# A change to a kernel

A Trainium2 kernel in raw Bass. Each change is traced through the code before it is run; then its result is given, and at the end why.

## The inputs

From the reference program:

~~~python
kernel_name = 'mk_decoder_postln_d1_seqx_r4_9ef18f'
~~~

The reference program's inputs, by name, type and shape:

~~~text
x: float32 [16, 128, 256]
ctx_1024: float32 [16, 128, 256]
L0_attn_wq_lin: float32 [256, 256]
L0_attn_bq_lin: float32 [256]
L0_attn_wk_lin: float32 [256, 256]
L0_attn_bk_lin: float32 [256]
L0_attn_wv_lin: float32 [256, 256]
L0_attn_bv_lin: float32 [256]
L0_attn_wq_loc: float32 [256, 256]
L0_attn_bq_loc: float32 [256]
L0_attn_wk_loc: float32 [256, 256]
L0_attn_bk_loc: float32 [256]
L0_attn_wv_loc: float32 [256, 256]
L0_attn_bv_loc: float32 [256]
L0_attn_wo: float32 [256, 256]
L0_attn_bo: float32 [256]
L0_attn_wg1: float32 [768, 256]
L0_attn_bg1: float32 [256]
L0_attn_wg2: float32 [256, 256]
L0_attn_bg2: float32 [256]
L0_attn_rel_bias: float32 [129, 16]
L0_attn_ln_g: float32 [256]
L0_attn_ln_b: float32 [256]
L0_xattn_Wq: float32 [256, 256]
L0_xattn_Wk: float32 [256, 256]
L0_xattn_Wv: float32 [256, 256]
L0_xattn_Wo: float32 [256, 256]
L0_ffn_router_weight: float32 [32, 256]
L0_ffn_router_bias: float32 [32]
L0_ffn_gate_w: float32 [32, 128, 256]
L0_ffn_up_w: float32 [32, 128, 256]
L0_ffn_down_w: float32 [32, 256, 128]
L0_ffn_shared_gate_w: float32 [256, 256]
L0_ffn_shared_up_w: float32 [256, 256]
L0_ffn_shared_down_w: float32 [256, 256]
~~~

## The kernel

This version passes the check below. Parts that the changes do not touch are left out, as marked.

~~~python
from contextlib import ExitStack
import concourse.bass as bass
import numpy as np
from concourse import mybir
F32 = mybir.dt.float32
F16 = mybir.dt.float16
ALU = mybir.AluOpType
ACT = mybir.ActivationFunctionType
AX_X = mybir.AxisListType.X
U32 = mybir.dt.uint32
P = 128
D = 256
KT = D // P
NB = 16
NH = 16
HD = D // NH
HALF = 32
NG = 4
GH = NH // NG
LN_EPS = 1e-5
NE = 32
NGRP = 4
EG = NE // NGRP
TOPK = 4
EI = 128
EW = 6 * EI
# ... lines 27 to 31 left out
QK_SCALE = float(HD) ** -0.5
NEG = -1e30
# ... lines 34 to 37 left out
C_XQ, C_XK, C_XV, C_XO = 0, 256, 512, 768
C_SG, C_SU, C_SD = 1024, 1280, 1536
C_RT, W2COLS = 1792, 1824
# ... lines 41 to 46 left out
def wait(eng, sem, value):
    if not isinstance(value, int) or value > 0:
        eng.wait_ge(sem, value)
# ... lines 50 to 54 left out
        for slot in range(unroll):
# ... lines 56 to 58 left out
def settle(eng, n, passed, sem, value):
    if not isinstance(n, int):
        eng.sem_inc(passed, 1)
        eng.wait_ge(sem, value)
def live(n, count=NB):
    return not isinstance(n, int) or 0 <= n < count
class Turns:
    def __init__(self, order, lags, reads, emptied):
        self.order, self.lags, self.reads, self.emptied = order, lags, reads, emptied
    def wait(self, pe, use, i):
        k = self.order.index(use)
        while True:
            k -= 3
            prev = self.order[k % len(self.order)]
            if prev is None:
                continue
            tile = i + k // len(self.order) - self.lags[prev]
            if not isinstance(tile, int) or 0 <= tile < NB:
                break
            if tile < -len(self.order):
                return
        pe.wait_ge(self.emptied[prev], self.reads.get(prev, 1) * (tile + 1))
def at(n):
    return bass.ds(n, 1)
def decoder_kernel(nc, x, ctx_t, wcat, vecs, rowvecs, rel_bias, consts, masks, experts, rbias_d, out, stop=9):
    es = ExitStack()
    with es:
# ... lines 86 to 91 left out
        banks = [es.enter_context(nc.psum_tensor(f"bank{i}", [P, 512], F32)) for i in range(8)]
        xs = sb("xs", [P, NB, D])
# ... lines 94 to 98 left out
        par = sb("par", [P, 2])
        vec = sb("vec", [P, NVEC])
        neghalf = sb("neghalf", [P, 1])
# ... lines 102 to 111 left out
        dve_passed, pool_passed = sem("dve_passed"), sem("pool_passed")
# ... lines 113 to 117 left out
        with ExitStack() as st:
# ... lines 119 to 200 left out
            with nc.Block() as block:
# ... lines 202 to 302 left out
                        def exps(g):
                            n, q = i - 2, p
                            if live(n):
                                act.wait_ge(sc_sub, NG * n + g + 1)
                                act.activation(sc[:, g], sc[:, g], ACT.Exp).then_inc(sc_exp, 1)
                        def pT_evac(g):
                            n, q = i - 2, p
                            if live(n):
                                act.wait_ge(pT_ps, NG * n + g + 1)
                                wait(act, pv_ps, NG * n + g - 1)
                                act.activation(pT[:, g % 2], pT_bank[g % 2][:].rearrange("p (h k) -> p h k", h=GH), ACT.Copy
                                               ).then_inc(pT_rd, 1)
# ... lines 315 to 525 left out
                def _(pe):
# ... lines 527 to 529 left out
                    def step(i, p, h):
# ... lines 531 to 537 left out
                        def scores(g):
                            if live(b):
                                pe.wait_ge(qlo_r, b + 1)
                                pe.wait_ge(klo_r, 2 * (b + 1))
                                wait(pe, sc_rd, NG * b + g - 1)
                                s = slice(32 * g, 32 * g + 32)
                                for m in range(KT):
                                    o = sc_bank[g % 2][:, m * 2 * P:(m + 1) * 2 * P]
                                    for t, (qq, kk) in enumerate(((q_hi, k_hi), (q_hi, k_lo), (q_lo, k_hi))):
                                        last = pe.matmul(o, qq[s, pb, m], kk[s, pb, m].rearrange("p b t -> p (b t)"),
                                                         start=t == 0, stop=t == 2)
                                last.then_inc(sc_ps, 1)
                        def transposed(g):
                            if live(b):
                                pe.wait_ge(sc_exp, NG * b + g + 1)
                                wait(pe, pT_rd, NG * b + g - 1)
                                for j in range(GH):
                                    last = pe.transpose(pT_bank[g % 2][:, j * P:(j + 1) * P], sc[:, g, j], ident[:])
                                last.then_inc(pT_ps, 1)
                        def weighted(g):
                            if live(b):
                                pe.wait_ge(pT_rd, NG * b + g + 1)
                                if g == 0:
                                    pe.wait_ge(emptied["PJ2"], b + 1)
                                    wait(pe, pv_rd, b)
                                for j, h in enumerate(group_heads(g)):
                                    last = pe.matmul(o_bank[:, h * (HD + 1):(h + 1) * (HD + 1)], pT[:, g % 2, j], vloc[:, pb, h],
                                                     start=True, stop=True)
                                last.then_inc(pv_ps, 1)
                        def token_major(u, col, width):
                            if live(a):
# ... lines 569 to 576 left out
                                last.then_inc(filled[u], 1)
                        def feature_major(u, col):
                            if live(a):
                                wait_turn(pe, u, i)
                                pe.wait_ge(hTlo_ready, a + 1)
                                for m in range(KT):
                                    t = 0
                                    for w, hp in ((w_hi, 0), (w_lo, 0), (w_hi, 1)):
                                        for k in range(KT):
                                            last = pe.matmul(bank_of[u][:, m * P:(m + 1) * P],
# ... lines 587 to 589 left out
                                last.then_inc(filled[u], 1)
                        scores(0)
                        scores(1)
                        if live(a):
                            wait_turn(pe, "T", i)
                            pe.wait_ge(xn_ready, a + 1)
                            for k in range(KT):
                                last = pe.transpose(bank_of["T"][:, k * P:(k + 1) * P], xn[:, pa, k * P:(k + 1) * P], ident[:])
                            last.then_inc(filled["T"], 1)
                        if live(c):
# ... lines 600 to 602 left out
                            for s in range(2):
                                for k in range(KT):
                                    last = pe.transpose(bank_of["T2"][:, (2 * s + k) * P:(2 * s + k + 1) * P],
                                                        lw[:, pc, s, k * P:(k + 1) * P], ident[:])
                            last.then_inc(filled["T2"], 1)
                        if live(d):
# ... lines 609 to 611 left out
                            for m_, w in ((mix_hi, w_hi), (mix_hi, w_lo), (mix_lo, w_hi)):
                                for k in range(KT):
                                    last = pe.matmul(bank_of["WO"][:, 0:D], m_[:, pd, k], w[:, k, C_WO:C_WO + D], start=t == 0, stop=t == 5)
                                    t += 1
                            last.then_inc(filled["WO"], 1)
                        if live(b):
                            pe.wait_ge(kq_ready, b + 1)
                            for k in range(KT):
                                wait_turn(pe, f"KV{k}", i)
                                pe.matmul(bank_of[f"KV{k}"][:, 0:D + 1], kq[:, pb, k * P:(k + 1) * P], vlin[:, pb], start=True, stop=True
                                          ).then_inc(filled[f"KV{k}"], 1)
                        transposed(0)
                        scores(2)
                        token_major("PJ1", C_KVLIN, 2 * D)
                        weighted(0)
                        transposed(1)
                        scores(3)
                        if live(c):
                            wait_turn(pe, "Z1", i)
                            pe.wait_ge(lwlo_r, c + 1)
                            for m in range(KT):
                                t = 0
                                for w, hp in ((w_hi, 0), (w_lo, 0), (w_hi, 1)):
                                    for k in range(6):
                                        lo = hp == 1
                                        if k < 4:
                                            act_ = (lwT_lo if lo else lwT_hi)[:, pc, k]
                                        else:
                                            act_ = (hT_lo if lo else hT_hi)[:, at(c), k - 4].rearrange("p a t -> p (a t)")
                                        col = C_WG1 + (k // 2) * D + m * P
                                        last = pe.matmul(bank_of["Z1"][:, m * P:(m + 1) * P], w[:, k % 2, col:col + P], act_,
                                                         start=t == 0, stop=t == 17)
                                        t += 1
                            last.then_inc(filled["Z1"], 1)
                        weighted(1)
# ... lines 647 to 649 left out
                        weighted(2)
# ... lines 651 to 653 left out
                        weighted(3)
                        if live(c):
                            wait_turn(pe, "Z2", i)
                            pe.wait_ge(z1lo_r, c + 1)
                            for m in range(KT):
                                t = 0
                                for w, z in ((w_hi, z1_hi), (w_lo, z1_hi), (w_hi, z1_lo)):
                                    for k in range(KT):
                                        last = pe.matmul(bank_of["Z2"][:, m * P:(m + 1) * P], w[:, k, C_WG2 + m * P:C_WG2 + (m + 1) * P],
                                                         z[:, pc, k], start=t == 0, stop=t == 5)
                                        t += 1
                            last.then_inc(filled["Z2"], 1)
                        if live(b):
                            wait_turn(pe, "NUM", i)
                            pe.wait_ge(emptied["KV1"], b + 1)
                            for k in range(KT):
                                last = pe.matmul(bank_of["NUM"][:, 0:D + 1], kq[:, pb, D + k * P:D + (k + 1) * P], kvs[:, pb, k],
                                                 start=k == 0, stop=k == 1)
                            last.then_inc(filled["NUM"], 1)
                    pipeline(pe, LAG, step)
        of_stage1 = stage_sems[lasting:]
        if stop >= 2:
            c = Shared()
            c.sem, c.banks, c.x_rows, c.y_rows = sem, banks, x_rows, y_rows
            c.xs, c.xT_hi_all, c.xT_lo_all, c.w_hi, c.w_lo = xs, hT_hi, hT_lo, w2_hi, w2_lo
            c.ident, c.par, c.neghalf = ident, par, neghalf
            c.tri, c.rbias = sb("tri", [P, P]), sb("rbias", [P, NE])
            c.ones = sb("ones", [P, P])
            c.we_hi, c.we_lo = sb("we_hi", [P, NE, EW], F16), sb("we_lo", [P, NE, EW], F16)
# ... lines 683 to 686 left out
            c.dve_passed, c.pool_passed = dve_passed, pool_passed
# ... lines 688 to 705 left out
def cross_attention(nc, c, ctx_t, experts, consts, rbias_d, out, stop):
    sem, banks, xs, w_hi, w_lo, ident, par, neghalf = c.sem, c.banks, c.xs, c.w_hi, c.w_lo, c.ident, c.par, c.neghalf
    ctx_tiles = ctx_t.rearrange("(k p) (b t) -> p k b t", p=P, t=P)
    shared = c
    with ExitStack() as st:
        def s2(name, shape, dt=F32):
            return st.enter_context(nc.sbuf_tensor(name, shape, dt))
        cst = s2("cst", [P, 2, KT, P])
        c_hi = s2("c_hi", [P, 2, KT, P], F16)
        c_lo = s2("c_lo", [P, 2, KT, P], F16)
        xcur = s2("xcur", [P, 2, D])
        xT_hi = s2("xT_hi", [P, 2, KT, P], F16)
        xT_lo = s2("xT_lo", [P, 2, KT, P], F16)
        xq_hi = s2("xq_hi", [P, 2, KT, P], F16)
        xq_lo = s2("xq_lo", [P, 2, KT, P], F16)
        xk_hi = s2("xk_hi", [P, 2, KT, 2, P], F16)
        xk_lo = s2("xk_lo", [P, 2, KT, 2, P], F16)
        xv = s2("xv", [P, 2, NH, HD + 1])
        scx = s2("scx", [P, NG, GH, P])
        mxx = s2("mxx", [P, NG, GH])
        pTx = s2("pTx", [P, 2, GH, P])
        rsx = s2("rsx", [P, 2, NH])
        ao = s2("ao", [P, 2, D])
        aT_hi = s2("aT_hi", [P, 2, KT, P], F16)
        aT_lo = s2("aT_lo", [P, 2, KT, P], F16)
        yx = s2("yx", [P, 2, D])
        xstats = s2("xstats", [P, 2, 6])
        xmv = s2("xmv", [P, 2, 2])
# ... lines 734 to 740 stand in the diff
        emptied = {u: sem(f"rd_{u}") for u in ORDER}
        wait_turn = Turns(ORDER, LAGS, {"XPK": 2}, emptied).wait
        east = s2("east", [P, 2, EW])
        x2c = s2("x2c", [P, 2, D])
        rt_e = s2("rt_e", [P, 2, NE])
        rt_e1 = s2("rt_e1", [P, 2, NE])
        score = s2("score", [P, 2, NE])
        sfc = s2("sfc", [P, 2, NE])
        g8 = s2("g8", [P, 2, NGRP, 8])
        gsum = s2("gsum", [P, 2, NGRP + 8])
        gtop = s2("gtop", [P, 2, 8])
        grep = s2("grep", [P, 2, 8])
        gout = s2("gout", [P, 2, NGRP + 8])
# ... lines 754 to 764 left out
        we_in = [sem(f"we_in{k}") for k in range(2)]
        rc_in = sem("rc_in")
        we_hi_done = sem("we_hi_done")
        x2c_ready, x2Thi_r = sem("x2c_ready"), sem("x2Thi_r")
        sel_r = sem("sel_r")
        route_step, pos_r = sem("route_step"), sem("pos_r")
        g8_part = sem("g8_part")
        ROUTE_STEPS, SEL_LINK = 18, 14
        chi_r, clo_r = sem("chi_r"), sem("clo_r")
        xThi_r, xcur_r = sem("xThi_r"), sem("xcur_r")
        xqhi_r = sem("xqhi_r")
        xkhi_r = sem("xkhi_r")
        xsc_ps, xmx_r, xsc_rd, xsc_exp = sem("xsc_ps"), sem("xmx_r"), sem("xsc_rd"), sem("xsc_exp")
        xpT_ps, xpT_rd = sem("xpT_ps"), sem("xpT_rd")
        xpv_ps, xpv_rec, xpv_rd = sem("xpv_ps"), sem("xpv_rec"), sem("xpv_rd")
        aThi_r = sem("aThi_r")
        xln_stat, xln_mv, xln_var, xln_rstd = sem("xln_stat"), sem("xln_mv"), sem("xln_var"), sem("xln_rstd")
        x2_ready = sem("x2_ready")
        x2_out = sem("x2_out")
        LAG = 8
        with nc.Block() as block:
            @block.sync
            def _(sp):
                sp.dma_start(shared.tri[:], consts[:, P:2 * P]).then_inc(rc_in, 16)
                sp.dma_start(shared.rbias[:], rbias_d.rearrange("(a n) -> a n", a=1).broadcast_to([P, NE])).then_inc(rc_in, 16)
                def step(i, p, h):
                    wait(sp, clo_r, i - 1)
                    sp.dma_start(cst[:, p], ctx_tiles[:, :, at(i)].rearrange("p k a t -> p k (a t)")).then_inc(ctx_in[p], 16)
                    for q in range(2):
                        wait(sp, shared.we_lo_done, i * 2 + q - 1)
                        sp.dma_start(east[:, q], experts[:, at(i * 2 + q)].rearrange("p a w -> p (a w)")).then_inc(we_in[q], 16)
                pipeline(sp, 0, step)
                if stop == 2:
                    sp.wait_ge(x2_ready, NB)
                    sp.dma_start(out.rearrange("b p d -> p b d"), xs[:]).then_inc(x2_out, 16)
                    sp.wait_ge(x2_out, 16)
            @block.gpsimd
            def _(pool):
                for t, v in ((xv[:, :, :, HD:HD + 1], 1.0), (shared.ones[:], 1.0), (gsum[:, :, NGRP:], PAD),
                             (grep[:], PAD), (cand[:, :, NE:], PAD), (crep[:], PAD), (shared.count[:], 0.0)):
                    pool.memset(t, v).then_inc(ones_set, 1)
                def step(i, p, h):
                    n = i
# ... lines 808 to 813 stand in the diff
                            pool.wait_ge(we_hi_done, 2 * n + k + 1)
# ... lines 815 to 867 stand in the diff
                        wait(act, xsc_ps, NG * (n - 1))
# ... lines 869 to 885 stand in the diff
                        act.activation(shared.xT_hi_all[:, at(n)].rearrange("p a k t -> p (a k t)"), bank_of["T3"][:, 0:D], ACT.Copy
# ... lines 887 to 896 stand in the diff
                dve.wait_ge(rc_in, 32)
                dve.wait_ge(ones_set, 7)
                def step(i, p, h):
                    def soft(g):
                        n = i - 2
                        if live(n):
                            ps = sc_bank[g % 2][:].rearrange("p (h k) -> p h k", h=GH)
                            dve.wait_ge(xsc_ps, NG * n + g + 1)
                            wait(dve, xsc_rd, NG * (n - 1) + g + 1)
                            dve.reduce_max(mxx[:, g], ps, AX_X).then_inc(xmx_r, 1)
                            dve.wait_ge(xmx_r, NG * n + g + 1)
                            wait(dve, xpT_ps, NG * (n - 1) + g + 1)
# ... lines 909 to 914 stand in the diff
                        flat = "p a e -> p (a e)"
                        dve.wait_ge(filled["CN"], n + 1)
                        dve.tensor_tensor(shared.pos[:, one].rearrange(flat), bank_of["CN"][:, 0:NE], shared.count[:], ALU.add).then_inc(pos_r, 1)
                        dve.wait_ge(pos_r, n + 1)
                        dve.tensor_tensor(shared.count[:], bank_of["CN"][:, NE:2 * NE], shared.count[:], ALU.add).then_inc(emptied["CN"], 1)
                        dve.wait_ge(emptied["CN"], n + 1)
                    n = i
                    if live(n):
# ... lines 923 to 941 stand in the diff
                        dve.wait_ge(emptied["LG"], n + 1)
                        link(dve.tensor_scalar(rt_e1[:, q], rt_e[:, q], 1.0, None, ALU.add))
                        link(dve.reciprocal(score[:, q], rt_e1[:, q]))
                        link(dve.tensor_tensor(sfc[:, q], score[:, q], shared.rbias[:], ALU.add))
                        for g in range(NGRP):
                            settle(dve, n if g == 0 else 0, shared.dve_passed, rc_in, 32)
                            last = dve.max(g8[:, q, g], sfc[:, q, g * EG:(g + 1) * EG])
                            if g < NGRP - 1:
                                last.then_inc(g8_part, 1)
                        link(last)
                        dve.wait_ge(g8_part, (NGRP - 1) * (n + 1))
                        link(dve.tensor_tensor(gsum[:, q, 0:NGRP], g8[:, q, :, 0], g8[:, q, :, 1], ALU.add))
                        settle(dve, n, shared.dve_passed, rc_in, 32)
                        link(dve.max(gtop[:, q], gsum[:, q]))
                        link(dve.tensor_copy(grep[:, q, 0:2], gtop[:, q, 0:2]))
                        settle(dve, n, shared.dve_passed, rc_in, 32)
                        link(dve.match_replace(gout[:, q], grep[:, q], gsum[:, q], TAKEN))
                        link(dve.tensor_scalar(gmask[:, q], gout[:, q, 0:NGRP], TAKEN, None, ALU.is_equal))
                        link(dve.tensor_tensor(cand[:, q, 0:NE].rearrange("p (g e) -> p g e", g=NGRP),
                                               sfc[:, q].rearrange("p (g e) -> p g e", g=NGRP),
                                               gmask[:, q].unsqueeze(2).to_broadcast([P, NGRP, EG]), ALU.mult))
                        settle(dve, n, shared.dve_passed, rc_in, 32)
                        link(dve.max(ctop[:, q], cand[:, q]))
                        link(dve.tensor_copy(crep[:, q, 0:TOPK], ctop[:, q, 0:TOPK]))
                        settle(dve, n, shared.dve_passed, rc_in, 32)
                        link(dve.match_replace(cout[:, q], crep[:, q], cand[:, q], TAKEN))
                        wait(dve, filled["CN"], n - 1)
                        link(dve.tensor_scalar(selc[:, q], cout[:, q, 0:NE], TAKEN, None, ALU.is_equal))
                        dve.tensor_copy(shared.sel[:, at(n)].rearrange("p a e -> p (a e)"), selc[:, q]).then_inc(sel_r, 1)
                        link(dve.scalar_tensor_tensor(wraw[:, q], cout[:, q, 0:NE], TAKEN, score[:, q], ALU.is_equal, ALU.mult,
                                                      accum_out=wsum[:, q]))
                        link(dve.tensor_scalar(wsum[:, q], wsum[:, q], 1e-20, None, ALU.add))
                        link(dve.reciprocal(winv[:, q], wsum[:, q]))
# ... lines 975 to 1031 stand in the diff
                pe.wait_ge(ones_set, 7)
                pe.wait_ge(rc_in, 32)
                def step(i, p, h):
                    n, a, b, c, d = i, i - 1, i - 2, i - 3, i - 4
                    pa, pb, pc, pd = 1 - p, p, 1 - p, p
                    def scores(g):
                        if live(b):
                            pe.wait_ge(emptied["XPQ"], b + 1)
                            pe.wait_ge(emptied["XPK"], 2 * (b + 1))
                            wait(pe, xsc_rd, NG * b + g - 1)
                            s = slice(32 * g, 32 * g + 32)
                            for m in range(KT):
                                o = sc_bank[g % 2][:, m * 2 * P:(m + 1) * 2 * P]
                                for t, (qq, kk) in enumerate(((xq_hi, xk_hi), (xq_hi, xk_lo), (xq_lo, xk_hi))):
                                    last = pe.matmul(o, qq[s, pb, m], kk[s, pb, m].rearrange("p b t -> p (b t)"),
# ... lines 1047 to 1066 stand in the diff
                        for m in range(tiles):
                            t = 0
                            for x_, y_ in ((0, 0), (0, 1), (1, 0)):
                                for k in range(KT):
                                    last = pe.matmul(bank_of[u][:, m * width:(m + 1) * width], lhs(x_, k, m), rhs(y_, k, m),
                                                     start=t == 0, stop=t == 5)
# ... lines 1073 to 1133 stand in the diff
                        pe.matmul(bank_of["CN"][:, 0:NE], shared.tri[:], selc[:, p], start=True, stop=True)
                        pe.matmul(bank_of["CN"][:, NE:2 * NE], shared.ones[:], selc[:, p], start=True, stop=True
                                  ).then_inc(filled["CN"], 1)
                pipeline(pe, LAG, step)
def expert_layer(nc, c, consts, out):
    sem, banks, xs, W, ident, neghalf = c.sem, c.banks, c.xs, (c.w_hi, c.w_lo), c.ident, c.neghalf
    X = (c.xT_hi_all, c.xT_lo_all)
    E = (c.we_hi, c.we_lo)
    CT = 2
    NCH = NB // CT
    CW = CT * P
    U = 4
    LAG3 = 6
# ... lines 1147 to 1150 left out
    with ExitStack() as st:
# ... lines 1152 to 1160 left out
        after = s3("after", [P, NE])
# ... lines 1162 to 1213 left out
        with nc.Block() as block:
            @block.sync
            def _(sp):
# ... lines 1217 to 1228 left out
                def final(i, p, h):
                    sp.wait_ge(fin_r, i + 1)
                    sp.dma_start(out[at(i)].rearrange("a p d -> p (a d)"), fin[:, p]).then_inc(sent[p], 16)
# ... lines 1232 to 1235 left out
            def _(pool):
# ... lines 1237 to 1247 left out
                for n in range(NB + 1):
# ... lines 1249 to 1254 left out
                    if n > 0:
# ... lines 1256 to 1258 left out
                        pool.tensor_tensor(frstd[:, m % 2], fvar[:, m % 2], neghalf[:], ALU.pow).then_inc(f_rstd, 1)
            @block.scalar
            def _(act):
                for n in range(0, NB, SPLIT):
                    act.activation(xhl[:, n:n + SPLIT, 0], xs[:, n:n + SPLIT], ACT.Copy).then_inc(xhi_r, 1)
                act.activation(ident16[:], ident[:], ACT.Copy).then_inc(id16_r, 1)
                def shared_chunk(i, p, h):
                    n = i
                    if live(n, NCH):
# ... lines 1268 to 1272 left out
                        act.activation(sh_hi[:, p], shid[:, p], ACT.Copy).then_inc(shhi_r, 1)
                pipeline(act, 2, shared_chunk, NCH)
                def tile(i, s, h):
                    n, q = i - 4, s
                    if live(n, NT):
                        act.wait_ge(eh_r, n + 1)
                        wait(act, dn_ps, n - U + 1)
                        act.activation(eh_hi[:, q], eh[:, q], ACT.Copy).then_inc(ehhi_r, 1)
# ... lines 1281 to 1286 left out
                    if live(n, NT):
                        act.wait_ge(dn_ps, n + 1)
                        wait(act, stored[q], 16 * (h + (s - 6) // U))
                        act.activation(yo[:, q], DN_BANK[q % 2][:, 0:D], ACT.Copy).then_inc(yo_r, 1)
                pipeline(act, LAG3, tile, NT, U)
            @block.vector
            def _(dve):
# ... lines 1294 to 1318 left out
                dve.tensor_scalar(y_ix[:], y8[:, :, 0:TOPK], -1.0, None, ALU.add).then_inc(y_ix_ready, 1)
# ... lines 1320 to 1395 left out
                def products(o, lhs, rhs, tiles, width):
                    for m in range(tiles):
                        t = 0
                        for x_, y_ in ((0, 0), (0, 1), (1, 0)):
                            for k in range(KT):
                                done = pe.matmul(o[:, m * width:(m + 1) * width], lhs(x_, k, m), rhs(y_, k, m),
                                                 start=t == 0, stop=t == 5)
                                t += 1
                    return done
# ... lines 1405 to 1468 left out
def host_arrays(a):
    L, X, F = "L0_attn_", "L0_xattn_", "L0_ffn_"
# ... lines 1471 to 1494 left out
~~~

## The check

Each version is built for the chip and then run in the instruction-level simulator with its race detector on. The run must end, and the outputs must be finite and agree with the reference within bounds. A version can fail by a data race, a semaphore race, a deadlock, NaN or inf, wrong values, a read of memory that it has not written, or a refusal by the build. The simulator fills memory that was never written with NaN and refuses most reads of bytes that still belong to an earlier tile.

## Change 1, to the kernel above

~~~diff
--- before.py
+++ after.py
@@ -734,7 +734,7 @@
         xvar = s2("xvar", [P, 2, 1])
         xrstd = s2("xrstd", [P, 2, 1])
         sc_bank, pT_bank, o_bank, turn = banks[0:2], banks[2:4], banks[4], banks[5:8]
-        ORDER = ["XT", "XT2", "XWO", "LG", "XPK", "XPQ", "XPV", "T3", "CN"]
+        ORDER = ["XT", "LG", "XWO", "XPK", "XPQ", "XPV", "XT2", "T3", "CN"]
         LAGS = {"XT": 0, "XT2": 3, "XWO": 4, "XPK": 1, "XPQ": 1, "XPV": 1, "LG": 6, "T3": 5, "CN": 6}
         bank_of = {u: turn[k % 3] for k, u in enumerate(ORDER)}
         filled = {u: sem(f"ps_{u}") for u in ORDER}
@@ -808,6 +808,13 @@
                     if live(n):
                         wait(pool, filled["XT"], n - 1)
                         pool.tensor_copy(xcur[:, p], xs[:, at(n)].rearrange("p a d -> p (a d)")).then_inc(xcur_r, 1)
+                    n, q = i - 4, p
+                    if live(n):
+                        wait(pool, xln_var, n + 1)
+                        wait(pool, x2c_ready, n - 1)
+                        pool.tensor_tensor(xrstd[:, q], xvar[:, q], neghalf[:], ALU.pow).then_inc(xln_rstd, 1)
+                        pool.wait_ge(x2c_ready, n + 1)
+                        pool.tensor_copy(xs[:, at(n)].rearrange("p a d -> p (a d)"), x2c[:, q]).then_inc(x2_ready, 1)
                     n = i
                     if live(n):
                         for k in range(2):
@@ -815,53 +822,43 @@
                             pool.tensor_tensor(shared.we_lo[:, at(n * 2 + k)].rearrange("p a w -> p (a w)"), east[:, k],
                                                shared.we_hi[:, at(n * 2 + k)].rearrange("p a w -> p (a w)"), ALU.subtract
                                                ).then_inc(shared.we_lo_done, 1)
-                    n, q = i - 4, p
-                    if live(n):
-                        wait(pool, xln_var, n + 1)
-                        wait(pool, x2c_ready, n - 1)
-                        pool.tensor_tensor(xrstd[:, q], xvar[:, q], neghalf[:], ALU.pow).then_inc(xln_rstd, 1)
-                        pool.wait_ge(x2c_ready, n + 1)
-                        pool.tensor_copy(xs[:, at(n)].rearrange("p a d -> p (a d)"), x2c[:, q]).then_inc(x2_ready, 1)
                 pipeline(pool, LAG, step)
             @block.scalar
             def _(act):
                 def step(i, p, h):
                     def exps(g):
-                        n, q = i - 2, p
+                        n = i - 2
                         if live(n):
                             act.wait_ge(xsc_rd, NG * n + g + 1)
                             act.activation(scx[:, g], scx[:, g], ACT.Exp).then_inc(xsc_exp, 1)
-                    def pT_evac(g):
-                        n, q = i - 2, p
+                    def probabilities(g):
+                        n = i - 2 if g < NG // 2 else i - 3
                         if live(n):
                             act.wait_ge(xpT_ps, NG * n + g + 1)
                             wait(act, xpv_ps, NG * n + g - 1)
                             act.activation(pTx[:, g % 2], pT_bank[g % 2][:].rearrange("p (h k) -> p h k", h=GH), ACT.Copy
                                            ).then_inc(xpT_rd, 1)
+                    exps(0)
+                    n = i
+                    if live(n):
+                        act.wait_ge(filled["XT"], n + 1)
+                        wait(act, filled["XPQ"], n - 1)
+                        act.activation(xT_hi[:, p], bank_of["XT"][:, 0:D].rearrange("p (k t) -> p k t", k=KT), ACT.Copy).then_inc(xThi_r, 1)
+                    probabilities(2)
+                    exps(1)
+                    probabilities(3)
+                    n, q = i - 6, p
+                    if live(n):
+                        act.wait_ge(filled["LG"], n + 1)
+                        wait(act, route_step, ROUTE_STEPS * (n - 2) + 1)
+                        act.activation(rt_e[:, q], bank_of["LG"][:, 0:NE], ACT.Exp, scale=-1.0).then_inc(emptied["LG"], 1)
                     n = i
                     if live(n):
                         wait(act, filled["XPV"], n - 1)
                         act.wait_ge(ctx_in[p], 16 * (h + 1))
                         act.activation(c_hi[:, p], cst[:, p], ACT.Copy).then_inc(chi_r, 1)
-                    exps(0)
-                    if live(n):
-                        act.wait_ge(filled["XT"], n + 1)
-                        wait(act, filled["XPQ"], n - 1)
-                        act.activation(xT_hi[:, p], bank_of["XT"][:, 0:D].rearrange("p (k t) -> p k t", k=KT), ACT.Copy).then_inc(xThi_r, 1)
-                    exps(1)
-                    n, q = i - 3, 1 - p
-                    if live(n):
-                        act.wait_ge(filled["XT2"], n + 1)
-                        wait(act, filled["XWO"], n - 1)
-                        act.activation(aT_hi[:, q], bank_of["XT2"][:, 0:D].rearrange("p (k t) -> p k t", k=KT), ACT.Copy).then_inc(aThi_r, 1)
-                    pT_evac(0)
-                    n, q = i - 6, p
-                    if live(n):
-                        act.wait_ge(filled["LG"], n + 1)
-                        wait(act, route_step, ROUTE_STEPS * (n - 2) + 1)
-                        act.activation(rt_e[:, q], bank_of["LG"][:, 0:NE], ACT.Exp, scale=-1.0).then_inc(emptied["LG"], 1)
-                    exps(2)
-                    pT_evac(1)
+                        act.wait_ge(we_in[0], 16 * (n + 1))
+                        act.activation(shared.we_hi[:, at(n * 2)].rearrange("p a w -> p (a w)"), east[:, 0], ACT.Copy).then_inc(we_hi_done, 1)
                     n, q = i - 1, 1 - p
                     if live(n):
                         act.wait_ge(filled["XPK"], n + 1)
@@ -869,17 +866,24 @@
                         for b in range(2):
                             act.activation(xk_hi[:, q, :, b], bank_of["XPK"][:, 0:D].rearrange("p (k t) -> p k t", k=KT), ACT.Copy,
                                            scale=par[:, b:b + 1]).then_inc(xkhi_r, 1)
-                    exps(3)
-                    pT_evac(2)
+                    exps(2)
+                    probabilities(0)
                     if live(n):
                         act.wait_ge(filled["XPQ"], n + 1)
                         act.activation(xq_hi[:, q], bank_of["XPQ"][:, 0:D].rearrange("p (k t) -> p k t", k=KT), ACT.Copy,
                                        scale=QK_SCALE).then_inc(xqhi_r, 1)
+                    exps(3)
+                    probabilities(1)
+                    if live(n):
                         act.wait_ge(filled["XPV"], n + 1)
                         wait(act, xpv_ps, NG * (n - 1))
                         act.activation(xv[:, q, :, 0:HD], bank_of["XPV"][:, 0:D].rearrange("p (h d) -> p h d", h=NH), ACT.Copy
                                        ).then_inc(emptied["XPV"], 1)
-                    pT_evac(3)
+                    n, q = i - 3, 1 - p
+                    if live(n):
+                        act.wait_ge(filled["XT2"], n + 1)
+                        wait(act, filled["XWO"], n - 1)
+                        act.activation(aT_hi[:, q], bank_of["XT2"][:, 0:D].rearrange("p (k t) -> p k t", k=KT), ACT.Copy).then_inc(aThi_r, 1)
                     n = i - 5
                     if live(n):
                         act.wait_ge(filled["T3"], n + 1)
@@ -887,10 +891,8 @@
                                        ).then_inc(x2Thi_r, 1)
                     n = i
                     if live(n):
-                        for k in range(2):
-                            act.wait_ge(we_in[k], 16 * (n + 1))
-                            act.activation(shared.we_hi[:, at(n * 2 + k)].rearrange("p a w -> p (a w)"), east[:, k], ACT.Copy
-                                           ).then_inc(we_hi_done, 1)
+                        act.wait_ge(we_in[1], 16 * (n + 1))
+                        act.activation(shared.we_hi[:, at(n * 2 + 1)].rearrange("p a w -> p (a w)"), east[:, 1], ACT.Copy).then_inc(we_hi_done, 1)
                 pipeline(act, LAG, step)
             @block.vector
             def _(dve):
@@ -909,6 +911,39 @@
                             dve.tensor_tensor(scx[:, g], ps, mxx[:, g].unsqueeze(2).to_broadcast([P, GH, P]), ALU.subtract
                                               ).then_inc(xsc_rd, 1)
                     soft(0)
+                    n = i
+                    if live(n):
+                        dve.wait_ge(xThi_r, n + 1)
+                        wait(dve, filled["XPQ"], n - 1)
+                        dve.tensor_tensor(xT_lo[:, p], bank_of["XT"][:, 0:D].rearrange("p (k t) -> p k t", k=KT), xT_hi[:, p], ALU.subtract
+                                          ).then_inc(emptied["XT"], 1)
+                    soft(1)
+                    n, q = i - 4, p
+                    if live(n):
+                        xt = xs[:, at(n)].rearrange("p a d -> p (a d)")
+                        dve.wait_ge(filled["XWO"], n + 1)
+                        wait(dve, x2c_ready, n - 1)
+                        dve.tensor_tensor(yx[:, q], bank_of["XWO"][:, 0:D], xt, ALU.add).then_inc(emptied["XWO"], 1)
+                        dve.wait_ge(emptied["XWO"], n + 1)
+                        wait(dve, xln_mv, n - 1)
+                        dve.bn_stats(xstats[:, q], yx[:, q]).then_inc(xln_stat, 1)
+                        dve.wait_ge(xln_stat, n + 1)
+                        wait(dve, x2c_ready, n - 1)
+                        settle(dve, n, shared.dve_passed, rc_in, 32)
+                        dve.bn_aggr(xmv[:, q], xstats[:, q]).then_inc(xln_mv, 1)
+                        dve.wait_ge(xln_mv, n + 1)
+                        wait(dve, xln_rstd, n - 1)
+                        dve.tensor_scalar(xvar[:, q], xmv[:, q, 1:2], LN_EPS, None, ALU.add).then_inc(xln_var, 1)
+                    n, q = i - 3, 1 - p
+                    if live(n):
+                        o = o_bank[:, 0:NH * (HD + 1)].rearrange("p (h d) -> p h d", h=NH)
+                        dve.wait_ge(xpv_ps, NG * (n + 1))
+                        wait(dve, xpv_rd, n - 1)
+                        dve.reciprocal(rsx[:, q], o[:, :, HD]).then_inc(xpv_rec, 1)
+                        dve.wait_ge(xpv_rec, n + 1)
+                        wait(dve, filled["XT2"], n - 1)
+                        dve.tensor_tensor(ao[:, q].rearrange("p (h d) -> p h d", h=NH), o[:, :, 0:HD],
+                                          rsx[:, q].unsqueeze(2).to_broadcast([P, NH, HD]), ALU.mult).then_inc(xpv_rd, 1)
                     n, q = i - 7, 1 - p
                     if live(n):
                         one = at(n)
@@ -923,19 +958,40 @@
                         dve.wait_ge(chi_r, n + 1)
                         wait(dve, filled["XPV"], n - 1)
                         dve.tensor_tensor(c_lo[:, p], cst[:, p], c_hi[:, p], ALU.subtract).then_inc(clo_r, 1)
-                    soft(1)
-                    if live(n):
-                        dve.wait_ge(xThi_r, n + 1)
-                        wait(dve, filled["XPQ"], n - 1)
-                        dve.tensor_tensor(xT_lo[:, p], bank_of["XT"][:, 0:D].rearrange("p (k t) -> p k t", k=KT), xT_hi[:, p], ALU.subtract
-                                          ).then_inc(emptied["XT"], 1)
+                    soft(2)
+                    n, q = i - 4, p
+                    if live(n):
+                        dve.wait_ge(xln_rstd, n + 1)
+                        wait(dve, filled["T3"], n - 1)
+                        wait(dve, x2_ready, n - 1)
+                        dve.tensor_scalar(x2c[:, q], yx[:, q], xmv[:, q, 0:1], xrstd[:, q],
+                                          ALU.subtract, ALU.mult).then_inc(x2c_ready, 1)
+                        dve.wait_ge(x2c_ready, n + 1)
+                    n, q = i - 1, 1 - p
+                    if live(n):
+                        wait(dve, xsc_ps, NG * (n - 1))
+                        for b in range(2):
+                            dve.wait_ge(xkhi_r, 2 * (n + 1))
+                            dve.scalar_tensor_tensor(xk_lo[:, q, :, b], bank_of["XPK"][:, 0:D].rearrange("p (k t) -> p k t", k=KT),
+                                                     par[:, b:b + 1], xk_hi[:, q, :, b], ALU.mult, ALU.subtract).then_inc(emptied["XPK"], 1)
+                    soft(3)
+                    n, q = i - 1, 1 - p
+                    if live(n):
+                        dve.wait_ge(xqhi_r, n + 1)
+                        dve.scalar_tensor_tensor(xq_lo[:, q], bank_of["XPQ"][:, 0:D].rearrange("p (k t) -> p k t", k=KT), QK_SCALE,
+                                                 xq_hi[:, q], ALU.mult, ALU.subtract).then_inc(emptied["XPQ"], 1)
                     n, q = i - 3, 1 - p
                     if live(n):
                         dve.wait_ge(aThi_r, n + 1)
                         wait(dve, filled["XWO"], n - 1)
                         dve.tensor_tensor(aT_lo[:, q], bank_of["XT2"][:, 0:D].rearrange("p (k t) -> p k t", k=KT), aT_hi[:, q], ALU.subtract
                                           ).then_inc(emptied["XT2"], 1)
-                    soft(2)
+                    n = i - 5
+                    if live(n):
+                        dve.wait_ge(x2Thi_r, n + 1)
+                        one = at(n)
+                        dve.tensor_tensor(shared.xT_lo_all[:, one].rearrange("p a k t -> p (a k t)"), bank_of["T3"][:, 0:D],
+                                          shared.xT_hi_all[:, one].rearrange("p a k t -> p (a k t)"), ALU.subtract).then_inc(emptied["T3"], 1)
                     n, q = i - 6, p
                     if live(n):
                         link = chain(dve, route_step, ROUTE_STEPS, n)
@@ -975,57 +1031,6 @@
                         link(dve.tensor_scalar(shared.wt[:, at(n)].rearrange("p a e -> p (a e)"), wraw[:, q], winv[:, q], ROUTE_SCALE,
                                                ALU.mult, ALU.mult))
                         dve.wait_ge(sel_r, n + 1)
-                    n, q = i - 4, p
-                    if live(n):
-                        xt = xs[:, at(n)].rearrange("p a d -> p (a d)")
-                        dve.wait_ge(filled["XWO"], n + 1)
-                        wait(dve, x2c_ready, n - 1)
-                        dve.tensor_tensor(yx[:, q], bank_of["XWO"][:, 0:D], xt, ALU.add).then_inc(emptied["XWO"], 1)
-                        dve.wait_ge(emptied["XWO"], n + 1)
-                        wait(dve, xln_mv, n - 1)
-                        dve.bn_stats(xstats[:, q], yx[:, q]).then_inc(xln_stat, 1)
-                        dve.wait_ge(xln_stat, n + 1)
-                        wait(dve, x2c_ready, n - 1)
-                        settle(dve, n, shared.dve_passed, rc_in, 32)
-                        dve.bn_aggr(xmv[:, q], xstats[:, q]).then_inc(xln_mv, 1)
-                        dve.wait_ge(xln_mv, n + 1)
-                        wait(dve, xln_rstd, n - 1)
-                        dve.tensor_scalar(xvar[:, q], xmv[:, q, 1:2], LN_EPS, None, ALU.add).then_inc(xln_var, 1)
-                    soft(3)
-                    n, q = i - 1, 1 - p
-                    if live(n):
-                        wait(dve, xsc_ps, NG * (n - 1))
-                        for b in range(2):
-                            dve.wait_ge(xkhi_r, 2 * (n + 1))
-                            dve.scalar_tensor_tensor(xk_lo[:, q, :, b], bank_of["XPK"][:, 0:D].rearrange("p (k t) -> p k t", k=KT),
-                                                     par[:, b:b + 1], xk_hi[:, q, :, b], ALU.mult, ALU.subtract).then_inc(emptied["XPK"], 1)
-                        dve.wait_ge(xqhi_r, n + 1)
-                        dve.scalar_tensor_tensor(xq_lo[:, q], bank_of["XPQ"][:, 0:D].rearrange("p (k t) -> p k t", k=KT), QK_SCALE,
-                                                 xq_hi[:, q], ALU.mult, ALU.subtract).then_inc(emptied["XPQ"], 1)
-                    n, q = i - 4, p
-                    if live(n):
-                        dve.wait_ge(xln_rstd, n + 1)
-                        wait(dve, filled["T3"], n - 1)
-                        wait(dve, x2_ready, n - 1)
-                        dve.tensor_scalar(x2c[:, q], yx[:, q], xmv[:, q, 0:1], xrstd[:, q],
-                                          ALU.subtract, ALU.mult).then_inc(x2c_ready, 1)
-                        dve.wait_ge(x2c_ready, n + 1)
-                    n, q = i - 2, p
-                    if live(n):
-                        o = o_bank[:, 0:NH * (HD + 1)].rearrange("p (h d) -> p h d", h=NH)
-                        dve.wait_ge(xpv_ps, NG * (n + 1))
-                        wait(dve, xpv_rd, n - 1)
-                        dve.reciprocal(rsx[:, q], o[:, :, HD]).then_inc(xpv_rec, 1)
-                        dve.wait_ge(xpv_rec, n + 1)
-                        wait(dve, filled["XT2"], n - 1)
-                        dve.tensor_tensor(ao[:, q].rearrange("p (h d) -> p h d", h=NH), o[:, :, 0:HD],
-                                          rsx[:, q].unsqueeze(2).to_broadcast([P, NH, HD]), ALU.mult).then_inc(xpv_rd, 1)
-                    n = i - 5
-                    if live(n):
-                        dve.wait_ge(x2Thi_r, n + 1)
-                        one = at(n)
-                        dve.tensor_tensor(shared.xT_lo_all[:, one].rearrange("p a k t -> p (a k t)"), bank_of["T3"][:, 0:D],
-                                          shared.xT_hi_all[:, one].rearrange("p a k t -> p (a k t)"), ALU.subtract).then_inc(emptied["T3"], 1)
                 pipeline(dve, LAG, step)
             @block.tensor
             def _(pe):
@@ -1047,20 +1052,22 @@
                                                      start=t == 0, stop=t == 2)
                             last.then_inc(xsc_ps, 1)
                     def transposed(g):
-                        if live(b):
-                            pe.wait_ge(xsc_exp, NG * b + g + 1)
-                            wait(pe, xpT_rd, NG * b + g - 1)
+                        t, slot = (b, pb) if g < NG // 2 else (c, pc)
+                        if live(t):
+                            pe.wait_ge(xsc_exp, NG * t + g + 1)
+                            wait(pe, xpT_rd, NG * t + g - 1)
                             for j in range(GH):
                                 last = pe.transpose(pT_bank[g % 2][:, j * P:(j + 1) * P], scx[:, g, j], ident[:])
                             last.then_inc(xpT_ps, 1)
                     def weighted(g):
-                        if live(b):
-                            pe.wait_ge(xpT_rd, NG * b + g + 1)
+                        t, slot = (b, pb) if g < NG // 2 else (c, pc)
+                        if live(t):
+                            pe.wait_ge(xpT_rd, NG * t + g + 1)
                             if g == 0:
-                                pe.wait_ge(emptied["XPV"], b + 1)
-                                wait(pe, xpv_rd, b)
+                                pe.wait_ge(emptied["XPV"], t + 1)
+                                wait(pe, xpv_rd, t)
                             for j, h in enumerate(group_heads(g)):
-                                last = pe.matmul(o_bank[:, h * (HD + 1):(h + 1) * (HD + 1)], pTx[:, g % 2, j], xv[:, pb, h],
+                                last = pe.matmul(o_bank[:, h * (HD + 1):(h + 1) * (HD + 1)], pTx[:, g % 2, j], xv[:, slot, h],
                                                  start=True, stop=True)
                             last.then_inc(xpv_ps, 1)
                     def products(u, lhs, rhs, tiles, width):
@@ -1073,61 +1080,61 @@
                                     t += 1
                         last.then_inc(filled[u], 1)
                     W = (w_hi, w_lo)
+                    C = (c_hi, c_lo)
+                    X = (xT_hi, xT_lo)
+                    Z = (shared.xT_hi_all, shared.xT_lo_all)
+                    e, f = i - 5, i - 6
                     scores(0)
-                    scores(1)
+                    transposed(2)
                     if live(n):
                         wait_turn(pe, "XT", i)
                         pe.wait_ge(xcur_r, n + 1)
                         for k in range(KT):
                             last = pe.transpose(bank_of["XT"][:, k * P:(k + 1) * P], xcur[:, p, k * P:(k + 1) * P], ident[:])
                         last.then_inc(filled["XT"], 1)
+                    scores(1)
+                    weighted(2)
+                    transposed(3)
+                    if live(f):
+                        wait_turn(pe, "LG", i)
+                        pe.wait_ge(emptied["T3"], f + 1)
+                        products("LG", lambda s, k, m: Z[s][:, at(f), k].rearrange("p a t -> p (a t)"),
+                                 lambda s, k, m: W[s][:, k, C_RT:C_RT + NE], 1, NE)
+                    if live(d):
+                        wait_turn(pe, "XWO", i)
+                        pe.wait_ge(emptied["XT2"], d + 1)
+                        A = (aT_hi, aT_lo)
+                        products("XWO", lambda s, k, m: A[s][:, pd, k], lambda s, k, m: W[s][:, k, C_XO:C_XO + D], 1, D)
+                    weighted(3)
+                    if live(a):
+                        wait_turn(pe, "XPK", i)
+                        pe.wait_ge(clo_r, a + 1)
+                        products("XPK", lambda s, k, m: W[s][:, k, C_XK + m * P:C_XK + (m + 1) * P], lambda s, k, m: C[s][:, pa, k], KT, P)
+                    scores(2)
+                    transposed(0)
+                    if live(a):
+                        wait_turn(pe, "XPQ", i)
+                        pe.wait_ge(emptied["XT"], a + 1)
+                        products("XPQ", lambda s, k, m: W[s][:, k, C_XQ + m * P:C_XQ + (m + 1) * P], lambda s, k, m: X[s][:, pa, k], KT, P)
+                    scores(3)
+                    weighted(0)
+                    transposed(1)
+                    if live(a):
+                        wait_turn(pe, "XPV", i)
+                        products("XPV", lambda s, k, m: C[s][:, pa, k], lambda s, k, m: W[s][:, k, C_XV:C_XV + D], 1, D)
+                    weighted(1)
                     if live(c):
                         wait_turn(pe, "XT2", i)
                         pe.wait_ge(xpv_rd, c + 1)
                         for k in range(KT):
                             last = pe.transpose(bank_of["XT2"][:, k * P:(k + 1) * P], ao[:, pc, k * P:(k + 1) * P], ident[:])
                         last.then_inc(filled["XT2"], 1)
-                    if live(d):
-                        wait_turn(pe, "XWO", i)
-                        pe.wait_ge(emptied["XT2"], d + 1)
-                        A = (aT_hi, aT_lo)
-                        products("XWO", lambda s, k, m: A[s][:, pd, k], lambda s, k, m: W[s][:, k, C_XO:C_XO + D], 1, D)
-                    C = (c_hi, c_lo)
-                    X = (xT_hi, xT_lo)
-                    Z = (shared.xT_hi_all, shared.xT_lo_all)
-                    e, f = i - 5, i - 6
-                    if live(f):
-                        wait_turn(pe, "LG", i)
-                        pe.wait_ge(emptied["T3"], f + 1)
-                        products("LG", lambda s, k, m: Z[s][:, at(f), k].rearrange("p a t -> p (a t)"),
-                                 lambda s, k, m: W[s][:, k, C_RT:C_RT + NE], 1, NE)
-                    transposed(0)
-                    if live(a):
-                        wait_turn(pe, "XPK", i)
-                        pe.wait_ge(clo_r, a + 1)
-                        products("XPK", lambda s, k, m: W[s][:, k, C_XK + m * P:C_XK + (m + 1) * P], lambda s, k, m: C[s][:, pa, k], KT, P)
-                    scores(2)
-                    weighted(0)
-                    transposed(1)
-                    scores(3)
-                    if live(a):
-                        wait_turn(pe, "XPQ", i)
-                        pe.wait_ge(emptied["XT"], a + 1)
-                        products("XPQ", lambda s, k, m: W[s][:, k, C_XQ + m * P:C_XQ + (m + 1) * P], lambda s, k, m: X[s][:, pa, k], KT, P)
-                    weighted(1)
-                    transposed(2)
-                    if live(a):
-                        wait_turn(pe, "XPV", i)
-                        products("XPV", lambda s, k, m: C[s][:, pa, k], lambda s, k, m: W[s][:, k, C_XV:C_XV + D], 1, D)
-                    weighted(2)
-                    transposed(3)
                     if live(e):
                         wait_turn(pe, "T3", i)
                         pe.wait_ge(x2c_ready, e + 1)
                         for k in range(KT):
                             last = pe.transpose(bank_of["T3"][:, k * P:(k + 1) * P], x2c[:, 1 - p, k * P:(k + 1) * P], ident[:])
                         last.then_inc(filled["T3"], 1)
-                    weighted(3)
                     if live(f):
                         wait_turn(pe, "CN", i)
                         pe.wait_ge(route_step, ROUTE_STEPS * f + SEL_LINK)
~~~

### Trace

1. The hunks, in order.
 - Constants: `ORDER` becomes XT, LG, XWO, XPK, XPQ, XPV, XT2, T3, CN. `bank_of` takes `turn[k % 3]`, so XT/XPK/XT2 share banks[5], LG/XPQ/T3 share banks[6], XWO/XPV/CN share banks[7].
 - Pool: the `xrstd` and `xs` copy block for tile i-4 moves ahead of the `we_lo` subtraction. Semaphores `xln_rstd`, `x2_ready`, `we_lo_done`.
 - Scalar: `pT_evac` becomes `probabilities`, with tile i-3 for g = 2, 3; the casts are reordered and the `we_hi` casts split into two places.
 - Vector: XT_lo, soft(1), the XWO block and the `ao` block now stand before the CN block; `ao` goes from tile i-2 to i-3; later blocks are reordered.
 - Tensor: `transposed`/`weighted` use tile c for g = 2, 3; the banked groups are issued in the new `ORDER`.

2. Turn waits from the new `ORDER`. `k -= 3`, then `tile = i + k // len(self.order) - self.lags[prev]`.
 - XT (0): prev XT2, tile i-1-3 = i-4.
 - LG (1): prev T3, tile i-1-5 = i-6.
 - XWO (2): k = -1, prev CN, tile i-1-6 = i-7.
 - XPK (3): prev XT, tile i. XPQ (4): prev LG, tile i-6. XPV (5): prev XWO, tile i-4.
 - XT2 (6): prev XPK, tile i-1, with count 2 per tile. T3 (7): prev XPQ, tile i-1. CN (8): prev XPV, tile i-1.
 The tensor code issues XT, LG, XWO, XPK, XPQ, XPV, XT2, T3, CN, which agrees with the list. The banks are therefore handed over in the order that the class assumes.

3. Do the counters for the split attention stay monotone? Per step the tensor queue issues W(2), W(3) of tile c = i-3, then W(0), W(1) of tile b = i-2. At i = 5 the `xpv_ps` values are 4·2+3, 4·2+4, 4·3+1, 4·3+2, so consecutive. `probabilities(0)` for tile 3 waits `xpv_ps` >= 4·3-1 = 11, which is W(2) of tile 2, the last reader of pTx slot 0. `weighted(0)` waits `xpv_rd` >= t = 3, three tiles read by the vector engine, tile 2 included. That block is `n, q = i - 3, 1 - p`, in the same step. These counts close.

4. Are the double-buffered slots still right? `xv[:, q]` with q = 1-p is written for tile i-1, and tile c = i-3 has the same parity. The write follows `wait(act, xpv_ps, NG * (n - 1))` with n = i-1, that is 4(i-2), which is W(3) of tile i-3. The slot is free. `ao[:, 1 - p]` for i-3 is read as `ao[:, pc]` with pc = 1-p after `pe.wait_ge(xpv_rd, c + 1)`. `scx[:, 2]` of tile c is read by `transposed(2)`; soft(2) of the next tile waits `xpT_ps` >= NG*(n-1)+3 before the overwrite. All three close on those lines.

5. Vector queue against the turn waits, which is where cross-engine order matters. The vector program per step is now soft(0), XT_lo, soft(1), XWO for i-4, `ao` for i-3, CN for i-7, c_lo, soft(2), and so on. The Trainium skill states that the vector queue is strict FIFO, so a wait in the XWO block holds back the CN block.
 Question: does the tensor engine, to fill XWO in step i, need something that the vector engine does after XWO in step i?
 - Tensor: `wait_turn(pe, "XWO", i)` becomes `pe.wait_ge(emptied["CN"], (i-7) + 1)` whenever 0 <= i-7 < 16.
 - Vector: `dve.wait_ge(filled["XWO"], n + 1)` with n = i-4 stands before the CN block of n = i-7, whose second `tensor_tensor` does `.then_inc(emptied["CN"], 1)`.

6. By hand for early steps. At i = 4, XWO has tile = -3, which is neither in range nor below -9, so the loop goes on: k = -4, prev XPV, tile = 4-1-1 = 2, wait `emptied["XPV"]` >= 3. That increment comes from the scalar engine in step 3. Steps 4, 5 and 6 thus do not wait for CN; the CN tiles are -3, -2, -1. XWO is filled for tiles 0, 1, 2.

7. Step i = 6: f = 0, so the first CN products are issued at the end of the tensor step, after `route_step` reaches 14; the vector routing for tile 0 is in step 6. So `filled["CN"]` becomes 1 and `emptied["CN"]` is still 0.

8. Step i = 7. Tensor: scores(0), transposed(2), XT, scores(1), weighted(2), transposed(3), LG, then XWO with tile = 7-1-6 = 0: wait `emptied["CN"]` >= 1. The live value is 0. Vector: soft(0), XT_lo, soft(1), then n = 3 in the XWO block: wait `filled["XWO"]` >= 4. The live value is 3, from steps 4 to 6. The CN block with n = 0, whose `filled["CN"]` >= 1 is already met, stands behind it in the same queue.
 The tensor engine waits for the vector engine's CN block and the vector engine waits for the tensor engine's XWO matmuls. Neither can go on.

9. Could anything else raise either semaphore? `filled["XWO"]` rises in `products("XWO", ...)` alone; `emptied["CN"]` rises on the `shared.count` addition alone in the printed code. The parts of `cross_attention` left out are declarations near the top. Both queues are in order for this purpose: the pull-ahead that the Trainium skill grants the tensor engine covers weight loads only, and a sequencer wait stands in the program stream. Nothing breaks the cycle.

10. Was it absent before? CN and XWO were at positions 8 and 2 as well, so the turn wait was the same tile i-7. The old vector step had CN directly after soft(0), ahead of the XWO block, and the tensor engine issued scores(0) before XWO. The cycle is new, made by inserting the XWO block above the CN block. The body of `pipeline` is left out, but a register-valued step would emit the same wait, and the cycle recurs for any i from 7 to 19.

11. Could another fault appear first, in steps 0 to 6? Pool waits `x2c_ready` for i-4 ahead of `we_lo`; the vector `x2c` in that step needs soft(2), which needs scores(2) and XPK. XPK needs `clo_r` of the previous tile, and c_lo needs `chi_r`, from an earlier scalar cast; none of those needs this step's `we_lo`. The scalar `we_hi` cast needs `we_in`, and the sync engine's wait `we_lo_done` >= 2i+q-1 refers to earlier Pool work. No cycle there. `probabilities(2)` needs `transposed(2)`, which needs exps(2) of the previous step. These close.

12. Weighing: the slots and banks traced are ordered, and no early race was found. The cycle at step 7 is met on every schedule. The forecast is a deadlock between tensor and vector over `emptied["CN"]` and `filled["XWO"]`.

Verdict before the run: it deadlocks (chance of passing: 3 in 100).

### Result

The version deadlocked.

~~~text
DeadlockException: Deadlock detected!
simulate(): machine quiescent with 5 timeline(s) still parked — deadlock:
  Core 0: DVE waits for PE, PE waits for DVE.
  The program has branches, so an instruction said to be still to come may never run.
  Core 0: DVE is stuck at I-5220 (EventSemaphore, just before kernel.py:926): ps_XWO (Sem190) is 3 and must be >= 4. PE I-7183 (Matmult, kernel.py:1078) would add 1, but comes 6 instructions after I-7177, where PE is stuck; 8 more instructions would add to it.
  Core 0: PE is stuck at I-7177 (EventSemaphore, just before kernel.py:1078): rd_CN (Sem205) is 0 and must be >= 1. DVE I-5240 (TensorTensor, kernel.py:954) would add 1, but comes 13 instructions after I-5220, where DVE is stuck; 11 more instructions would add to it.
  Core 0: SP is stuck at I-11305 (FusedRegOps, just before kernel.py:795): we_lo_done (Sem187) is 14 and must be >= 15. PL I-4065 (TensorTensor, kernel.py:822) would add 1, but comes 3 instructions after I-4060, where PL is stuck; 9 more instructions would add to it.
  Core 0: ACT is stuck at I-4468 (EventSemaphore, just before kernel.py:867): ps_XPK (Sem191) is 6 and must be >= 7. PE I-7202 (Matmult, kernel.py:1078) would add 1, but comes 23 instructions after I-7177, where PE is stuck; 5 more instructions would add to it.
  Core 0: PL is stuck at I-4060 (EventSemaphore, just before kernel.py:815): xln_var (Sem237) is 3 and must be >= 4. DVE I-5230 (TensorScalarPtr, kernel.py:936) would add 1, but comes 7 instructions after I-5220, where DVE is stuck; 8 more instructions would add to it.
~~~

## Trying a fix

Step 8 of the trace found this cycle. DVE holds at `ps_XWO` 3, needing 4, ahead of the `shared.count` addition; PE holds at `rd_CN` 0, needing 1, ahead of the XWO products. The repair must put the CN block ahead of the XWO block in the vector queue.

~~~diff
--- before.py
+++ after.py
@@ -919,4 +919,13 @@
                                           ).then_inc(emptied["XT"], 1)
                     soft(1)
+                    n, q = i - 7, 1 - p
+                    if live(n):
+                        one = at(n)
+                        flat = "p a e -> p (a e)"
+                        dve.wait_ge(filled["CN"], n + 1)
+                        dve.tensor_tensor(shared.pos[:, one].rearrange(flat), bank_of["CN"][:, 0:NE], shared.count[:], ALU.add).then_inc(pos_r, 1)
+                        dve.wait_ge(pos_r, n + 1)
+                        dve.tensor_tensor(shared.count[:], bank_of["CN"][:, NE:2 * NE], shared.count[:], ALU.add).then_inc(emptied["CN"], 1)
+                        dve.wait_ge(emptied["CN"], n + 1)
                     n, q = i - 4, p
                     if live(n):
@@ -945,13 +954,4 @@
                         dve.tensor_tensor(ao[:, q].rearrange("p (h d) -> p h d", h=NH), o[:, :, 0:HD],
                                           rsx[:, q].unsqueeze(2).to_broadcast([P, NH, HD]), ALU.mult).then_inc(xpv_rd, 1)
-                    n, q = i - 7, 1 - p
-                    if live(n):
-                        one = at(n)
-                        flat = "p a e -> p (a e)"
-                        dve.wait_ge(filled["CN"], n + 1)
-                        dve.tensor_tensor(shared.pos[:, one].rearrange(flat), bank_of["CN"][:, 0:NE], shared.count[:], ALU.add).then_inc(pos_r, 1)
-                        dve.wait_ge(pos_r, n + 1)
-                        dve.tensor_tensor(shared.count[:], bank_of["CN"][:, NE:2 * NE], shared.count[:], ALU.add).then_inc(emptied["CN"], 1)
-                        dve.wait_ge(emptied["CN"], n + 1)
                     n = i
                     if live(n):
~~~

The CN block for tile i-7 waits only for `filled["CN"]`, issued at the end of tensor step i-1, so `emptied["CN"]` rises before the vector queue stops at `filled["XWO"]`. No count or slot changes. The other waits of a full step, recounted for all five engines, found no second cycle. The remaining risk is a race that the deadlock hid from step 7 on, or a wait on a left-out line; both look small. Chance of passing: 88 in 100.

The patched version passed the check.

The run confirms that draining CN before XWO removes the cycle, though it was not run on a chip. The patch cures the fault and gives up only the CN block's new place below XWO and `ao`; by the printed code a place between `XT_lo` and `soft(1)` would also do, but it was not run. The forecast says the block "waits only for `filled["CN"]`": it also waits for `pos_r` and `emptied["CN"]`, which its own additions raise. The two hunks were tested together.

## Why change 1 failed

Where one in-order queue both empties a bank and waits for the fill that this emptying allows, the emptying block must stand first. The rule comes from the code and the runs bear it out. Before the change, the CN block's place directly after `soft(0)` protected these lines. A chip would hang too (not run): the Trainium skill's page on debugging hangs names unsatisfiable semaphore waits as a cause, and nothing here depends on the checker.

The trace in hindsight. The trace's forecast was right, and by the real cause. Step 8 decided it. Step 2's turn tiles recount correctly, as does step 6's fallback to XPV (tile 2, wait 3).

Step 10 noted that the body of `pipeline` is left out. The deadlock came at step 7, so it confirms the cycle there and does not show what a later, register-valued step would do; the pass of the patched version shows that the later steps run once CN is drained first.

Step 11's finding of no earlier cycle fits the message: each of the other three stuck engines waits on work behind the DVE and PE pair, or behind PL. The trace named no second fault, and the run of the patched version showed none.

To carry over. When blocks that empty rotating PSUM banks are reordered on one engine, compute which tile each turn wait names and check that its emptying block stands ahead of any wait in the same queue for the fill that this turn allows.
